# A change to a kernel

A Trainium2 kernel in raw Bass. Each change is traced through the code before it is run; then its result is given, and at the end why.

## The inputs

The reference program's inputs, by name, type and shape:

~~~text
L0_attn_x: float32 [8, 512, 256]
L0_attn_qkv_w: float32 [768, 256]
L0_attn_qkv_b: float32 [768]
L0_attn_w1w: float32 [64, 256]
L0_attn_w2w: float32 [64, 256]
L0_attn_r1w: float32 [64, 256]
L0_attn_r2w: float32 [64, 256]
L0_attn_memv_w: float32 [256, 256]
L0_attn_memv_b: float32 [256]
L0_attn_memg_w: float32 [16, 256]
L0_attn_memg_b: float32 [16]
L0_attn_mem_scale: float32 [16]
L0_attn_iter_mix: float32 []
L0_attn_out_w: float32 [256, 256]
L0_attn_out_b: float32 [256]
L0_attn_decay_logits: float32 [16]
L0_ffn_w1: float32 [4, 256, 1024]
L0_ffn_b1: float32 [4, 1024]
L0_ffn_w2: float32 [4, 1024, 256]
L0_ffn_b2: float32 [4, 256]
L0_ffn_wr: float32 [256, 4]
L0_ffn_br: float32 [4]
~~~

## The kernel

This version passes the check below. Parts that the changes do not touch are left out, as marked.

~~~python
from contextlib import ExitStack
import numpy as np
import concourse.bass as bass
from concourse import mybir
F32, F16, BF16, I32 = mybir.dt.float32, mybir.dt.float16, mybir.dt.bfloat16, mybir.dt.int32
ACT = mybir.ActivationFunctionType
ALU = mybir.AluOpType
AX = mybir.AxisListType
P = 128
B, T, D, H = 8, 512, 256, 16
DH = D // H
KC = D // P
C = T // P
NP2 = H // 2
NL = 6
W_SCALE = 64.0
# ... lines 17 to 20 left out
COL_END = 1296
LN_EPS = 1e-5
RSQRT_SEED = float(0x5F3759DF)
E, F = 4, 1024
N = B * T
# ... lines 26 to 30 left out
ROW = D + 4
BLOCKS = N // P
GROUPS = [(0, 8), (8, 16), (16, 24), (24, 28), (28, BLOCKS)]
CHUNK = 1024
RAW_B = range(4, 10)
CHUNKS = 4
def stages_of_a_step():
    shorter = {
# ... lines 39 to 51 stand in the diff
        13: [],
    }
    maxima = {1: 3, 2: 5, 3: 6, 4: 2, 5: 3, 6: 6, 7: 5, 8: 5, 9: 3, 10: 2}
    order, piece, top = [], 0, 0
    for n in range(14):
        scores = [("scores", piece + q) for q in range((4, 4, 2)[n % 3] if n < 12 else 0)]
        piece += len(scores)
# ... lines 59 to 64 left out
        lists = [x for x in (scores, tops, shorter[n], values) if x]
# ... lines 66 to 71 left out
    def after(stage, *more):
        at = order.index(stage) + 1
        order[at:at] = more
    for n in range(12):
        last = (4, 8, 10)[n % 3] + 10 * (n // 3) - 1
        after(("scores", last), ("mask", n))
    after(("lines_in", 3), ("exterior", 0), ("exterior", 1))
    for n in range(2, 9):
        after(("scores", 8 + n), ("exterior", n))
# ... lines 81 to 89 stand in the diff
        self.k, self.a, self.b = k, a, b
    def __add__(self, m):
        return Count(self.k, self.a, self.b + m)
# ... lines 93 to 128 left out
def attention_and_ffn(nc, x_tok, x_tr, w_proj, qk_bias, v_bias, mem_bias, gate_bias, mem_scale, iter_mix, decay_logits, w_out,
                      out_bias, w_route, b_route, w_1, b_1, w_2, b_2, out):
    ctx = ExitStack()
    with ctx:
        sb = lambda name, shape, dt: ctx.enter_context(nc.sbuf_tensor(name, shape, dt))
        ps = lambda name: ctx.enter_context(nc.psum_tensor(name, [P, 512], F32))
        sem = lambda name: ctx.enter_context(nc.semaphore(name))
# ... lines 136 to 161 left out
        w_stage, _ = carve(arena_b, 0, (KC, COL_END), F32)
# ... lines 163 to 171 left out
        w_ffn, _ = carve(arena_a, 0, (E * CHUNKS * 2 * CHUNK,), F16)
        w_by_expert = w_ffn.rearrange("p (e w) -> p e w", e=E)
        w_raw, _ = carve(arena_a, 2 * 4 * CHUNK, (E * CHUNKS, CHUNK), F32)
# ... lines 175 to 216 left out
        before = sb("before", [P, P], BF16)
# ... lines 218 to 220 left out
        mem_b = sb("mem_b", [P, D], F32)
# ... lines 222 to 224 left out
        out_b = sb("out_b", [P, D], F32)
# ... lines 226 to 239 left out
        res_of = [sb(f"res{n}", [P, C, ROW], F32) for n in range(2)]
# ... lines 241 to 267 left out
        mean_var = sb("mean_var", [P, C, 2], F32)
        rs = sb("rs", [P, 4, C], F32)
# ... lines 270 to 296 left out
        flip_ready, flip_done = map(sem, ("flip_ready", "flip_done"))
        small_in, w_in, w_rest_in, const_in, act_const, w_hi_done, dve_const, decay_set, decay_chain, tab_out, tab_in, rows_init = map(sem, (
            "small_in", "w_in", "w_rest_in", "const_in", "act_const", "w_hi_done", "dve_const", "decay_set", "decay_chain", "tab_out", "tab_in", "rows_init"))
        ident_set, masks_set, zeroed, route_set, fill_set, fill_out = map(sem, (
            "ident_set", "masks_set", "zeroed", "route_set", "fill_set", "fill_out"))
        x_in, xhi_done, xlo_done = map(sem, ("x_in", "xhi_done", "xlo_done"))
        qk_ready, qk_hi, qk_lo = map(sem, ("qk_ready", "qk_hi", "qk_lo"))
        rows_in = [sem(f"rows_in{m}") for m in range(2)]
        rows_out = [sem(f"rows_out{m}") for m in range(4)]
        sm_ready, mt_ready, sm_read, maxes_done, mrow_done, mrow_in = map(sem, ("sm_ready", "mt_ready", "sm_read", "maxes_done", "mrow_done", "mrow_in"))
        st_ready, exp_done, masked, pv_done, o_evac = map(sem, ("st_ready", "exp_done", "masked", "pv_done", "o_evac"))
        vm_ready, v_done, mv_done, ln_ready, ln_done = map(sem, (
            "vm_ready", "v_done", "mv_done", "ln_ready", "ln_done"))
        pool_chain, dve_chain_n, dve_chain_m, dve_chain_t, dve_chain_o, dve_chain_g, dve_chain_s = map(sem, (
            "pool_chain", "dve_chain_n", "dve_chain_m", "dve_chain_t", "dve_chain_o", "dve_chain_g", "dve_chain_s"))
        sq_done, ninv_done, outer_done, cs_ready, cs_read, memarg_done, memexp_done = map(sem, (
            "sq_done", "ninv_done", "outer_done", "cs_ready", "cs_read", "memarg_done", "memexp_done"))
        ot_ready, ot_read, z_done, zt_ready, zt_done, op_ready, y_done = map(sem, (
# ... lines 315 to 324 stand in the diff
        gb_done, gb_hi_done, gb_lo_done, c_ready, c_read, base_done = map(sem, (
            "gb_done", "gb_hi_done", "gb_lo_done", "c_ready", "c_read", "base_done"))
        rows_x_in = [sem(f"rows_x_in{n}") for n in range(2)]
        xt_ready, xt_hi_s, xt_lo_s, row_info, u_ready, gelu_done, ghi_done, hid_done = map(sem, (
            "xt_ready", "xt_hi_s", "xt_lo_s", "row_info", "u_ready", "gelu_done", "ghi_done", "hid_done"))
        y_ready, y_read, yg_done, added, b1_set, f_chain = map(sem, ("y_ready", "y_read", "yg_done", "added", "b1_set", "f_chain"))
        fin_in = [sem(f"fin_in{n}") for n in range(len(GROUPS))]
        fin_stats, fin_chain, fin_done, fin_done_pool, out_s = map(sem, ("fin_stats", "fin_chain", "fin_done", "fin_done_pool", "out_s"))
# ... lines 333 to 336 left out
        N_TABLES = 2 * (T - 1).bit_length()
        block = ctx.enter_context(nc.Block())
        stages = stages_of_a_step()
# ... lines 340 to 346 stand in the diff
            for stage, n in stages:
                if parts.get(stage, c) and stage in mine:
                    mine[stage](n)
        def schedule(eng, step):
            step(0, 0, True, False, False)
            step(1, 1, True, True, False)
            with eng.Fori(0, (B - 4) // 2) as k:
                step(Count(k, 2, 2), 0, True, True, True)
                step(Count(k, 2, 3), 1, True, True, True)
            step(B - 2, 0, True, True, True)
            step(B - 1, 1, True, True, True)
            step(B, 0, False, True, True)
            step(B + 1, 1, False, False, True)
# ... lines 360 to 373 left out
        def half(t):
            return t // 2 if isinstance(t, int) else Count(t.k, t.a // 2, t.b // 2)
# ... lines 376 to 378 left out
        def later(i, n):
            return (i if isinstance(i, int) else i.b) >= n
# ... lines 381 to 383 left out
        def _(sp):
# ... lines 385 to 395 left out
            sp.dma_start(mem_b[:, :], bc(mem_bias, D)).then_inc(const_in, 16)
            sp.dma_start(gate_b[:, :], bc(gate_bias, H)).then_inc(const_in, 16)
            sp.dma_start(mem_s[:, :], bc(mem_scale, H)).then_inc(const_in, 16)
            sp.dma_start(out_b[:, :], bc(out_bias, D)).then_inc(const_in, 16)
# ... lines 400 to 424 left out
            def load_residual(b, par):
                sp.dma_start(res_of[par][:, :, 0:D], x_tok[bass.ds(value(b), 1), :, :, :].rearrange("o p c d -> p (o c) d")).then_inc(res_in[par], 16)
            def rows_to_dram(a):
# ... lines 428 to 430 left out
                for m in range(4):
                    sp.wait_ge(qk_lo, n_of(4 * a + m + 1))
                    rows, order = ((q_rows, (1, 0)), (k_rows, (0, 1)))[m // 2]
                    for n, part in enumerate(order):
                        sp.dma_start(rows[m % 2, 16 * n:16 * n + 16, :, :].rearrange("d j t -> j d t"), qk_parts[:, m, part, :]).then_inc(rows_out[m], 16)
# ... lines 436 to 454 left out
            def step(i, par, ab, c, t):
                if isinstance(i, int) and i == B:
                    sp.wait_ge(st_ready, 40 * (B - 1))
                    for m in (0, 1):
                        load_weights(m)
                    sp.wait_ge(ln_ready, 4 * B)
                    sp.wait_ge(xlo_done, B)
                    for m in range(4):
                        sp.wait_ge(rows_out[m], 32 * B)
                    sp.wait_ge(z_done, 4 * (B - 1))
# ... lines 465 to 467 left out
                if ab:
                    if not later(i, 1):
# ... lines 470 to 474 left out
                if t:
                    b = i - 2
                    sp.wait_ge(x1_done, n_of(4 * b + 4))
                    sp.dma_start(sums[bass.ds(value(b * T), T), :].rearrange("(c p) d -> p c d", p=P), res_of[par][:, :, 0:D]).then_inc(x1_out_s, 16)
                if ab and before_end(i, 1):
                    rows_to_dram(i + 1)
                    if not later(i, 1):
                        const_row_of_keys(1)
                    rows_from_dram(i + 1, 1 - par, 0)
                if isinstance(i, int) and i == B:
                    sp.wait_ge(cs_ready, 6 * B)
# ... lines 486 to 491 left out
                    if before_end(i, 1):
                        rows_from_dram(i + 1, 1 - par, 1)
                if ab:
# ... lines 495 to 501 stand in the diff
            load_x(1)
            rows_to_dram(0)
            sp.wait_ge(rows_init, 64)
            const_row_of_keys(0)
# ... lines 506 to 512 stand in the diff
                first = sp.value_load(tab_i[0:1, 1, bass.ds(value(t), 1)], min_val=0, max_val=E * REGION - ROWS)
                sp.dma_start(rows_x[par], slots[bass.ds(first, ROWS), :].rearrange("(r p) d -> p r d", p=P)).then_inc(rows_x_in[par], 16)
            def tile(t, par, up, down):
# ... lines 516 to 535 left out
        def _(pool):
# ... lines 537 to 556 left out
            def powers_of_decays():
                pool.wait_ge(decay_set, 2)
                n, done = 1, 0
                while n < T:
# ... lines 561 to 565 left out
                    pool.wait_ge(decay_chain, done)
# ... lines 567 to 570 left out
            def later_constants():
# ... lines 572 to 587 left out
                pool.tensor_scalar(fillers[:, :, D:D + 1], lane[:, 0:2].unsqueeze(2), float(N), None, ALU.add).then_inc(fill_set, 1)
# ... lines 589 to 592 left out
            def step(i, par, ab, c, t):
# ... lines 594 to 602 left out
                def split_next(_):
                    if later(i, 1):
                        split_x(i + 1, 1 - par)
                def mask(n):
# ... lines 607 to 617 left out
                def exterior(n):
# ... lines 619 to 622 left out
                    if n < 6:
# ... lines 624 to 626 left out
                        pool.tensor_tensor(dst[:, :, at:at + m], two[:, :, first + 1:4],
                                           one[:, :, first:first + 1].broadcast_to([P, nl, m]), ALU.mult).then_inc(pool_chain, 1)
                    elif n == 6:
                        before_it(6)
                        pool.tensor_tensor(ln, ta, tb, ALU.subtract).then_inc(pool_chain, 1)
                    elif n == 7:
# ... lines 633 to 637 left out
                def own(n):
                    if n == 0:
                        pool.wait_ge(ninv_done, n_of(b + 1))
                        if not later(i, 2):
                            pool.wait_ge(fill_out, 16 * (E + 1))
                        pool.tensor_tensor(t2[:, 0, :, :], lines[:, 0, :, :], ninv[:, 0, :].unsqueeze(2).broadcast_to([P, H * C, NL]),
                                           ALU.mult).then_inc(pool_chain, 1)
                    elif n < 5:
                        if n == 1:
                            before_it(9)
                            if later(i, 2):
                                pool.wait_ge(cs_ready, n_of(6 * b))
                        pool.tensor_tensor(outer[:, :, n - 1, :].rearrange("p h (a e) -> p h a e", a=NL),
                                           by_line(lines)[:, :, n - 1, :].unsqueeze(3).broadcast_to([P, H, NL, NL]),
                                           by_line(t2)[:, :, n - 1, :].unsqueeze(2).broadcast_to([P, H, NL, NL]), ALU.mult).then_inc(pool_chain, 1)
                    else:
                        dst, source, add = ((C, C - 1, 0), (C + 1, C, 1))[(n - 5) // 2]
                        before_it(8 + n)
                        if n % 2:
                            pool.tensor_tensor(outer[:, :, dst, :], outer[:, :, source, :],
                                               delta[:, :].unsqueeze(2).broadcast_to([P, H, NL * NL]), ALU.mult).then_inc(pool_chain, 1)
# ... lines 659 to 680 stand in the diff
            split_x(1, 1)
            later_constants()
            schedule(pool, step)
            def tile(t, par, up, down):
                if down:
                    for m in range(2):
                        pool.wait_ge(yg_done, n_of(2 * (t - 1) + m + 1))
                        if m == 0 and later(t, 2):
# ... lines 689 to 692 left out
            pool.wait_ge(x1_out_s, 16 * B)
            ffn_schedule(pool, tile)
            for g, (first, end) in enumerate(GROUPS):
                pool.wait_ge(fin_chain, 14 * (g + 1))
                for n in of_pool(range(first, end)):
                    pool.tensor_scalar(fin[:, n, :], fin[:, n, :], rs_f[:, 1, n:n + 1], shift_f[:, n:n + 1], ALU.mult, ALU.add).then_inc(fin_done_pool, 1)
# ... lines 699 to 704 stand in the diff
            def split_x(a, par):
                act.wait_ge(x_in, n_of(16 * a + 16))
                act.activation(x_hi[par][:, :, 2:], x_f[:, :, :], ACT.Copy).then_inc(xhi_done, 1)
            split_x(0, 0)
            act.wait_ge(w_in, 16)
            act.activation(w_hi[:, :, 0:COL_VM], w_stage[:, :, 0:COL_VM], ACT.Copy, scale=W_SCALE).then_inc(w_hi_done, 1)
            def weights(n):
# ... lines 712 to 715 left out
                if n == 6:
                    act.wait_ge(st_ready, 40 * B)
                act.activation(w_ffn[:, 2 * CHUNK * n:2 * CHUNK * n + CHUNK], raw_chunks(n)[:, 0, :], ACT.Copy, scale=W_SCALE).then_inc(whi_done, 1)
            def queries(a, m):
                act.wait_ge(qk_ready, n_of(4 * a + m + 1))
                if later(a, 1):
                    act.wait_ge(rows_out[m], n_of(32 * a))
                act.activation(qk_parts[:, m, 0, :], ms_ps[m % 2][:, :], ACT.Identity, bias=qk_b[:, m:m + 1]).then_inc(qk_hi, 1)
            def step(i, par, ab, c, t):
                def split_next(_):
                    if later(i, 1):
                        act.wait_ge(ln_ready, n_of(4 * i))
                    split_x(i + 1, 1 - par)
                def values_in(n):
                    b = i - 1
                    act.wait_ge(vm_ready, n_of(4 * b + n + 1))
                    if n == 0 and not later(i, 2):
                        act.wait_ge(route_set, 21)
                    if n == 0 and later(i, 2):
                        act.wait_ge(pv_done, n_of(12 * b))
                    act.activation(v_aug[:, n, :, 0:DH], ms_ps[0][:, 0:D].rearrange("p (h d) -> p h d", d=DH), ACT.Copy,
                                   scale=1.0 / W_SCALE).then_inc(v_done, 1)
                    act.activation(mv_of[1 - par][:, n, :], ms_ps[0][:, D:2 * D], ACT.Copy, scale=1.0 / W_SCALE).then_inc(mv_done, 1)
                res = res_of[par]
                def normalise(n):
# ... lines 741 to 746 stand in the diff
                def z_rows(n):
                    b = i - 2
                    act.wait_ge(zt_ready, n_of(4 * b + n + 1))
                    act.activation(z_t[:, n, :, :], ms_ps[n % 2][:, 0:D].rearrange("p (k t) -> p k t", k=KC), ACT.Copy).then_inc(zt_done, 1)
                def x1_rows(n):
# ... lines 752 to 754 left out
                def lines_out(n):
                    b = i - 1
                    if n == 0 and later(i, 2):
# ... lines 758 to 761 left out
                    act.activation(gate_raw[:, place_of(n), :], bank[:, 256:256 + H], ACT.Copy, scale=1.0 / W_SCALE)
                    act.activation(pts[:, :, :, place_of(n), :], bank[:, 0:256].rearrange("p (a h d) -> p a h d", a=4, d=4), ACT.Copy,
                                   scale=1.0 / W_SCALE).then_inc(ln_done, 1)
                def exps(piece):
# ... lines 766 to 769 left out
                    if q % 4 == 0 and (n >= 3 or later(i, 2)):
                        act.wait_ge(pv_done, n_of(12 * b + n - 2))
                    act.activation(probs[:, q, :], st_ps[piece % 2][:, :], ACT.Exp, scale=SCORE_SCALE).then_inc(exp_done, 1)
                def o_out(n):
# ... lines 774 to 777 left out
                    if g == 0 and later(i, 2):
                        act.wait_ge(ot_ready, n_of(4 * b))
                    act.activation(o_t[:, g, :], pv_ps[:, :], ACT.Copy).then_inc(o_evac, 1)
                def gate_exps(_):
                    act.wait_ge(gate_arg, n_of(i - 1))
                    act.activation(gk[:, 1, :], gk[:, 0, :], ACT.Exp).then_inc(gate_exp, 1)
                def maxima_rows(_):
                    for p in range(2):
                        act.wait_ge(mt_ready, n_of(2 * i + p + 1))
                        if p == 0 and later(i, 1):
                            act.wait_ge(mrow_in, n_of(32 * i))
                        act.activation(max_row[:, p, :], sm_ps[1 + p][0:32, 0:P], ACT.Copy, scale=-1.0 / M_SCALE).then_inc(mrow_done, 1)
# ... lines 790 to 796 stand in the diff
            act.wait_ge(w_rest_in, 16)
            act.activation(w_hi[:, :, COL_VM:], w_stage[:, :, COL_VM:], ACT.Copy, scale=W_SCALE).then_inc(w_hi_done, 1)
            act.wait_ge(dve_const, 3)
            for m in range(4):
# ... lines 801 to 806 stand in the diff
            act.activation(gelu_warm[:, :], gb[:, 0:1], ACT.Gelu)
            def rows_high(t, par):
                act.wait_ge(xt_ready, n_of(t + 1))
                if later(t, 2):
                    act.wait_ge(u_ready, n_of(HC * (t - 1)))
                act.activation(xt_hi[par], ms_ps[0][:, :].rearrange("p (k t) -> p k t", k=KC), ACT.Copy).then_inc(xt_hi_s, 1)
            def tile(t, par, up, down):
                if up:
                    act.wait_ge(b1_set, n_of(t + 1))
                    for hc in range(HC):
                        act.wait_ge(u_ready, n_of(HC * t + hc + 1))
                        if hc >= 4 or later(t, 1):
                            act.wait_ge(hid_done, n_of(HC * t + hc - 3))
                        act.activation(g_32[:, hc % 4, :], u_bank(hc)[:, 0:ROWS], ACT.Gelu, bias=b1_now[:, par, hc:hc + 1],
                                       scale=1.0 / W_SCALE).then_inc(gelu_done, 1)
# ... lines 822 to 825 left out
            for g, (first, end) in enumerate(GROUPS):
                act.wait_ge(fin_chain, 14 * (g + 1))
                for n in of_act(range(first, end)):
                    act.activation(fin[:, n, :], fin[:, n, :], ACT.Identity, bias=shift_f[:, n:n + 1], scale=rs_f[:, 1, n:n + 1]).then_inc(fin_done, 1)
        @block.tensor
        def _(pe):
# ... lines 832 to 840 left out
            def step(i, par, ab, c, t):
# ... lines 842 to 859 left out
                def values_in(n):
# ... lines 861 to 869 left out
                def scores(piece):
# ... lines 871 to 890 left out
                def values(n):
                    b, g, cls = i - 1, n // 3, n % 3
                    pe.wait_ge(masked, n_of(12 * b + n + 1))
                    if n == 0:
                        pe.wait_ge(v_done, n_of(4 * b + 4))
                        if not later(i, 2):
                            pe.wait_ge(bias_done, 1)
# ... lines 898 to 940 left out
                def maxima_to_rows(_):
                    pe.wait_ge(maxes_done, n_of(4 * i + 4))
                    for p in range(2):
                        pe.transpose(sm_ps[1 + p][0:32, 0:P], maxes[:, 32 * p:32 * p + 32], ident[:, :]).then_inc(mt_ready, 1)
                def memory(q):
# ... lines 946 to 978 left out
                def x1_to_rows(n):
                    b, res = i - 2, res_of[par]
# ... lines 981 to 994 left out
                def rank(_):
                    b = i - 2
                    pe.wait_ge(rank_in, n_of(b + 1))
# ... lines 998 to 1002 left out
                    last.then_inc(rank_ready, 1)
# ... lines 1004 to 1029 left out
            def rows_of(t, par):
                pe.wait_ge(rows_x_in[par], n_of(16 * half(t) + 16))
# ... lines 1032 to 1083 left out
        def _(dve):
# ... lines 1085 to 1112 left out
            def deviation(mean_var, rs, k):
                var, y, h, u = (rs[:, n, :] for n in range(4))
                if k == 0:
                    return dve.tensor_scalar(var, mean_var[:, :, 1], LN_EPS, None, ALU.add)
                if k == 1:
                    return dve.tensor_scalar(h.bitcast(I32), var.bitcast(I32), 1, None, ALU.arith_shift_right)
                if k == 2:
                    return dve.tensor_scalar(y.bitcast(I32), h.bitcast(I32), -1.0, RSQRT_SEED, ALU.mult, ALU.add)
                if k == 3:
                    return dve.tensor_scalar(var, var, -0.5, None, ALU.mult)
                if k % 3 == 1:
                    return dve.tensor_tensor(u, y, y, ALU.mult)
                if k % 3 == 2:
                    return dve.tensor_tensor(h, u, var, ALU.mult)
                return dve.scalar_tensor_tensor(y, h, 1.5, y, ALU.add, ALU.mult)
            def weights(n):
# ... lines 1129 to 1132 left out
            def queries(a, m):
                dve.wait_ge(qk_hi, n_of(4 * a + m + 1))
                dve.scalar_tensor_tensor(qk_parts[:, m, 1, :], ms_ps[m % 2][:, :], qk_b[:, m:m + 1], qk_parts[:, m, 0, :],
# ... lines 1136 to 1142 stand in the diff
                    ins.then_inc(dve_chain_t, 1)
                def t_wait():
# ... lines 1145 to 1152 stand in the diff
                    b = i - 2
                    if part == 0:
                        for n in range(C):
                            dve.wait_ge(y_done, n_of(4 * b + n + 1))
                            t_chain(dve.bn_stats(bst[:, n, :], res[:, n, 0:D]))
                        for n in range(C):
                            dve.wait_ge(dve_chain_t, n_of(NT * b + n + 1))
# ... lines 1160 to 1169 stand in the diff
                NR = 19
                rl = [0]
                def r_chain(ins):
                    rl[0] += 1
                    ins.then_inc(lg_chain, 1)
                def r_wait():
                    dve.wait_ge(lg_chain, n_of(NR * (i - 2) + rl[0]))
                def choose(_):
                    b = i - 2
                    dve.wait_ge(lg_ready, n_of(b + 1))
                    dve.tensor_tensor(lg[:, :, :], ms_ps[0][:, 0:C * E].rearrange("p (n e) -> p n e", e=E),
                                      b_r[:, :].unsqueeze(1).broadcast_to([P, C, E]), ALU.add).then_inc(lg_done, 1)
                    dve.wait_ge(lg_done, n_of(b + 1))
                    for e in range(E - 1):
                        one = lg[:, :, e:e + 1].broadcast_to([P, C, E - 1 - e])
# ... lines 1185 to 1187 left out
                    r_chain(dve.tensor_reduce(place[:, :, :], beaten[:, :, :, :], AX.X, ALU.add))
                    r_wait()
                    dve.tensor_scalar(taken[:, :, :], place[:, :, :], 2.0, None, ALU.is_lt).then_inc(rank_in, 1)
# ... lines 1191 to 1193 left out
                    r_chain(dve.tensor_tensor(picked[:, :, :, :], chosen[:, :, :, :], lg[:, :, :].unsqueeze(1).broadcast_to([P, 2, C, E]), ALU.mult))
                    r_wait()
                    r_chain(dve.tensor_reduce(lk[:, :, :], picked[:, :, :, :], AX.X, ALU.add))
                    r_wait()
                    dve.tensor_tensor(gk[:, 0, :], lk[:, 1, :], lk[:, 0, :], ALU.subtract).then_inc(gate_arg, 1)
                    r_chain(dve.tensor_copy(res[:, :, D], token[:, :]))
                    r_chain(dve.tensor_tensor(picked[:, 0, :, :], chosen[:, 0, :, :], iota_e[:, :].unsqueeze(1).broadcast_to([P, C, E]), ALU.mult))
# ... lines 1201 to 1203 left out
                def place_rows(_):
                    b = i - 2
                    dve.wait_ge(rank_ready, n_of(b + 1))
                    dve.tensor_tensor(slot_f[:, :, :], ms_ps[1][:, 0:C * E].rearrange("p (n e) -> p n e", e=E),
                                      first_free[:, :].unsqueeze(1).broadcast_to([P, C, E]), ALU.add).then_inc(rank_read, 1)
                    dve.wait_ge(rank_read, n_of(2 * b + 1))
                    dve.tensor_tensor(first_free[:, :], first_free[:, :], ms_ps[1][:, C * E:(C + 1) * E], ALU.add).then_inc(rank_read, 1)
                    dve.wait_ge(gate_exp, n_of(b + 1))
# ... lines 1212 to 1215 left out
                    r_chain(dve.tensor_tensor(res[:, :, D + 1], gk[:, 1, :], gk[:, 0, :], ALU.mult))
                    r_wait()
                    dve.tensor_tensor(res[:, :, D + 2], gk[:, 0, :], res[:, :, D + 1], ALU.subtract)
                    dve.wait_ge(rank_read, n_of(2 * b + 2))
                    r_chain(dve.tensor_tensor(picked[:, :, :, :], chosen[:, :, :, :], slot_f[:, :, :].unsqueeze(1).broadcast_to([P, 2, C, E]), ALU.mult))
                    r_wait()
                    dve.tensor_reduce(slot_k[:, :, :], picked[:, :, :, :], AX.X, ALU.add).then_inc(slot_done, 1)
                    dve.wait_ge(slot_done, n_of(b + 1))
                    dve.tensor_copy(slot_i[:, par, :, :], slot_k[:, :, :]).then_inc(routed, 1)
                    assert rl[0] == NR, rl
                def maxima(piece):
                    dve.wait_ge(sm_ready, n_of(40 * i + piece + 1))
                    dve.tensor_reduce(maxes_of_blocks[:, piece // 5, piece % 5, :], sm_ps[piece % 3][:, :].rearrange("p (m s) -> p m s", s=P),
                                      AX.X, ALU.max).then_inc(sm_read, 1)
                def maxima_of_rows(_):
                    dve.wait_ge(sm_read, n_of(40 * i + 40))
                    if later(i, 1):
                        dve.wait_ge(mt_ready, n_of(2 * i))
                    by_tile = maxes[:, :].rearrange("p (a j n) -> p a j n", a=2, n=C)
                    by_piece = maxes_of_blocks[:, :, :, :].rearrange("p j q m -> p q j m")
                    halves = maxes_of_blocks[:, :, 4, :].rearrange("p j (a m) -> p a j m", a=2)
# ... lines 1237 to 1243 stand in the diff
                    dve.wait_ge(sq_done, n_of(b + 1))
                    if not later(i, 2):
                        dve.wait_ge(tab_in, 16 * N_TAB_IN)
                    dve.tensor_reduce(n2[:, :, :].rearrange("p a l -> p (a l)"), t1[:, :, :, :].rearrange("p a l d -> p (a l) d"), AX.X, ALU.add).then_inc(dve_chain_n, 1)
# ... lines 1248 to 1260 left out
                def memory(q):
# ... lines 1262 to 1267 left out
                    dve.tensor_tensor(mr[:, 0:nl, :, :], ms_ps[q % 2][:, 0:nl * 36].rearrange("p (l a e) -> p l a e", a=NL, e=NL),
                                      lines[:, 1, l0:l0 + nl, ::-1].unsqueeze(2).broadcast_to([P, nl, NL, NL]), ALU.mult).then_inc(cs_read, 1)
                    dve.wait_ge(cs_read, n_of(6 * b + q + 1))
                    m_chain(dve.tensor_reduce(rdm[:, l0:l0 + nl, :], mr[:, 0:nl, :, :], AX.X, ALU.add))
                NS, NG = 9, 5
                def memory_scores(b):
# ... lines 1274 to 1282 left out
                    s_chain(dve.tensor_reduce(s12[:, 0, :], rp, AX.X, ALU.add))
# ... lines 1284 to 1286 left out
                    s_chain(dve.tensor_reduce(s12[:, 1, :], rp, AX.X, ALU.add))
# ... lines 1288 to 1293 left out
                    s_chain(dve.tensor_tensor(sg[:, 0, :].rearrange("p (h c) -> p h c", c=C), s12[:, 0, :].rearrange("p (h c) -> p h c", c=C),
                                              mem_s[:, :].unsqueeze(2).broadcast_to([P, H, C]), ALU.mult))
                    dve.wait_ge(ln_done, n_of(4 * b + 4))
                    s_chain(dve.tensor_tensor(sg[:, 1, :].rearrange("p (h c) -> p c h", c=C), gate_raw[:, :, :],
                                              gate_b[:, :].unsqueeze(1).broadcast_to([P, C, H]), ALU.add))
                    s_wait()
                    dve.tensor_scalar(sg[:, :, :], sg[:, :, :], -85.0, None, ALU.max).then_inc(memarg_done, 1)
                def o_out(n):
# ... lines 1302 to 1306 left out
                    dve.tensor_tensor(zs[:, n, :].rearrange("p (h d) -> p h d", d=DH), ot[:, :, 0:DH],
                                      rec[:, n, :].unsqueeze(2).broadcast_to([P, H, DH]), ALU.mult).then_inc(ot_read, 1)
                def z(n):
# ... lines 1310 to 1316 stand in the diff
                    b, links = i - 2, [0]
                    def g_link(ins):
                        links[0] += 1
# ... lines 1320 to 1325 left out
                    g_link(dve.tensor_reduce(gated[:, :], sg2[:, 0, :].rearrange("p (h c) -> p c h", c=C), AX.X, ALU.add))
                    g_link(dve.tensor_scalar(gated[:, :], gated[:, :], 1.0 / H, None, ALU.mult))
                    assert links[0] == NG
                run({"first_weights": weights, "weights": weights, "queries": lambda m: queries(i + 1, m), "projection": residual,
                     "layernorm": layernorm_1, "logits": choose, "rank": place_rows, "norms": norms, "maxima": maxima, "maxima_rows": maxima_of_rows, "memory": memory,
                     "memory_scores": lambda _: memory_scores(i - 2), "memory_gates": gates,
                     "last_memory_scores": lambda _: memory_scores(i - 1), "o_tokens": o_out, "z": z}, i, ab, c, t)
            for m in range(4):
                queries(0, m)
# ... lines 1335 to 1337 left out
            dve.tensor_tensor(out_b[:, :], out_b[:, :], pv_ps[:, 0:D], ALU.add).then_inc(bias_done, 1)
# ... lines 1339 to 1397 left out
            dve.tensor_tensor(base, base, c_sum[:, :].unsqueeze(1).broadcast_to([P, E, D]), ALU.add).then_inc(base_done, 1)
# ... lines 1399 to 1404 left out
            def bias_for(t, par):
                if later(t, 2):
                    dve.wait_ge(gelu_done, n_of(HC * (t - 1)))
                dve.tensor_copy(b1_now[:, par, :].unsqueeze(1), b1_all[:, expert_of(t), :]).then_inc(b1_set, 1)
# ... lines 1409 to 1411 left out
            def tile(t, par, up, down):
                def row_gates():
                    dve.wait_ge(rows_x_in[par], n_of(16 * half(t) + 16))
# ... lines 1415 to 1467 left out
            def deviations(g):
                first, end = GROUPS[g]
                mean_var, rs = mean_var_f[:, first:end, :], rs_f[:, :, first:end]
                for k in range(14):
# ... lines 1472 to 1475 left out
                    if k < 13:
                        deviation(mean_var, rs, k).then_inc(fin_chain, 1)
                    else:
                        dve.scalar_tensor_tensor(shift_f[:, first:end], mean_var[:, :, 0], -1.0, rs[:, 1, :], ALU.mult, ALU.mult).then_inc(fin_chain, 1)
# ... lines 1480 to 1525 left out
~~~

## The check

Each version is built for the chip and then run in the instruction-level simulator with its race detector on. The run must end, and the outputs must be finite and agree with the reference within bounds. A version can fail by a data race, a semaphore race, a deadlock, NaN or inf, wrong values, a read of memory that it has not written, or a refusal by the build. The simulator fills memory that was never written with NaN and refuses most reads of bytes that still belong to an earlier tile.

## Change 1, to the kernel above

~~~diff
--- before.py
+++ after.py
@@ -39,13 +39,13 @@
         0: [("o_tokens", 0), ("o_tokens", 1), ("o_tokens", 2), ("memory_scores", 0), ("o_tokens", 3), ("values_in", 0)],
         1: [("memory_gates", 0), ("values_in", 1), ("lines_in", 0), ("values_in", 2), ("lines_in", 1), ("values_in", 3), ("z", 0), ("z", 1), ("lines_in", 2)],
         2: [("z", 2), ("lines_in", 3), ("z", 3), ("weights", 6), ("weights", 7), ("split", 0), ("z_rows", 0), ("z_rows", 1), ("z_rows", 2)],
-        3: [("z_rows", 3), ("weights", 8), ("projection", 0), ("projection", 1), ("weights", 9), ("projection", 2), ("projection", 3), ("nothing", 0), ("layernorm", 0), ("weights", 10)],
-        4: [("queries", 0), ("layernorm", 1), ("queries", 1), ("layernorm", 2), ("norms", 0), ("queries", 2), ("layernorm", 3)],
-        5: [("layernorm", 4), ("queries", 3), ("layernorm", 5), ("layernorm", 6), ("layernorm", 7), ("weights", 11), ("weights", 12), ("nothing", 1)],
-        6: [("first_weights", 0), ("normalise", 0), ("normalise", 1), ("normalise", 2), ("x1_rows", 0), ("x1_rows", 1), ("first_weights", 1), ("normalise", 3)],
-        7: [("x1_rows", 2), ("x1_rows", 3), ("first_weights", 2), ("weights", 13)],
-        8: [("logits", 0), ("memory", 0), ("memory", 1), ("first_weights", 3)],
-        9: [("gates", 0), ("rank", 0), ("weights", 14), ("weights", 15), ("nothing", 2), ("nothing", 3), ("memory", 2), ("memory", 3)],
+        3: [("z_rows", 3), ("weights", 8), ("projection", 0), ("projection", 1), ("weights", 9), ("projection", 2), ("projection", 3), ("nothing", 0), ("layernorm", 0), ("layernorm", 1), ("weights", 10)],
+        4: [("queries", 0), ("seed", 0), ("queries", 1), ("layernorm", 2), ("norms", 0), ("queries", 2), ("layernorm", 3)],
+        5: [("normalise", 0), ("queries", 3), ("normalise", 1), ("normalise", 2), ("x1_rows", 0), ("normalise", 3), ("x1_rows", 1), ("weights", 11), ("weights", 12), ("nothing", 1)],
+        6: [("first_weights", 0), ("x1_rows", 2), ("x1_rows", 3), ("first_weights", 1), ("logits", 0)],
+        7: [("first_weights", 2), ("gates", 0), ("weights", 13)],
+        8: [("rank", 0), ("memory", 0), ("memory", 1), ("first_weights", 3)],
+        9: [("weights", 14), ("weights", 15), ("nothing", 2), ("nothing", 3), ("memory", 2), ("memory", 3)],
         10: [("first_weights", 4), ("memory", 4), ("first_weights", 5), ("maxima_rows", 0)],
         11: [("memory", 5)],
         12: [("last_memory_scores", 0)],
@@ -81,9 +81,11 @@
     after(("mask", 4), ("own", 0))
     for n in range(1, 9):
         after(("scores", 18 + n), ("own", n))
-    after(("mask", 9), ("value_bias", 0))
-    after(("mask", 10), ("row_bias", 0))
-    after(("mask", 11), *(("scatter", n) for n in range(2 * C)))
+    for n in range(C):
+        after(("scores", 27 + n), ("value_bias", n))
+        after(("scores", 36 + n), ("row_bias", n))
+    for n in range(2 * C):
+        after(("scores", 32 + n), ("scatter", n))
     return order
 class Count:
     def __init__(self, k, a, b):
@@ -315,10 +317,12 @@
             "ot_ready", "ot_read", "z_done", "zt_ready", "zt_done", "op_ready", "y_done"))
         res_in = [sem(f"res_in{n}") for n in range(2)]
         bias_ready, bias_done, mvb_done, norm_ready = map(sem, ("bias_ready", "bias_done", "mvb_done", "norm_ready"))
+        var_done, seed_log, seed_done = map(sem, ("var_done", "seed_log", "seed_done"))
         res_done, x1_done, x1_out_s, x1t_ready, x1t_done, lg_ready, lg_done = map(sem, (
             "res_done", "x1_done", "x1_out_s", "x1t_ready", "x1t_done", "lg_ready", "lg_done"))
-        rank_in, rank_ready, rank_read, gate_arg, gate_exp, routed, scattered, lg_chain = map(sem, (
-            "rank_in", "rank_ready", "rank_read", "gate_arg", "gate_exp", "routed", "scattered", "lg_chain"))
+        scattered = [sem(f"scattered{n}") for n in range(2)]
+        rank_in, rank_ready, rank_read, gate_arg, gate_exp, routed, lg_chain = map(sem, (
+            "rank_in", "rank_ready", "rank_read", "gate_arg", "gate_exp", "routed", "lg_chain"))
         slot_done, key_const = map(sem, ("slot_done", "key_const"))
         raw_in = [sem(f"raw_in{m}") for m in range(2 * E)]
         whi_done, wlo_done, ffn_const, table_done = map(sem, ("whi_done", "wlo_done", "ffn_const", "table_done"))
@@ -340,7 +344,7 @@
         def run(mine, i, ab, c, t):
             at = i if isinstance(i, int) else None
             parts = {"maxima": ab, "maxima_rows": ab, "queries": ab and at != B - 1, "split": ab and at != B - 1, "flip": at == 0, "first_weights": at == B, "weights": at == B + 1, "nothing": at == B + 1}
-            for stage in ("o_tokens", "memory_gates", "z", "z_rows", "projection", "layernorm", "normalise", "x1_rows", "logits", "gates", "rank"):
+            for stage in ("o_tokens", "memory_gates", "z", "z_rows", "projection", "layernorm", "seed", "normalise", "x1_rows", "logits", "gates", "rank"):
                 parts[stage] = t
             parts["scatter"] = t
             parts["memory_scores"], parts["last_memory_scores"] = t and at != B + 1, at == B
@@ -495,7 +499,7 @@
                     if t:
                         sp.wait_ge(x1_out_s, n_of(16 * (i - 1)))
                         sp.wait_ge(x1t_ready, n_of(4 * (i - 1)))
-                        sp.wait_ge(scattered, n_of(128 * (i - 1)))
+                        sp.wait_ge(scattered[par], n_of(128 * half(i)))
                         n_of.stand(i)
                     load_residual(i, par)
             sp.wait_ge(xlo_done, 1)
@@ -506,7 +510,8 @@
             for m in range(2):
                 rows_from_dram(0, 0, m)
             schedule(sp, step)
-            sp.wait_ge(scattered, 128 * B)
+            for done in scattered:
+                sp.wait_ge(done, 64 * B)
             sp.wait_ge(fill_out, 16 * (E + 1))
             sp.wait_ge(table_done, 2)
             def load_rows(t, par):
@@ -659,22 +664,24 @@
                         else:
                             pool.tensor_tensor(outer[:, :, dst, :], outer[:, :, dst, :], outer[:, :, add, :],
                                                ALU.add).then_inc(pool_chain if n == 6 else outer_done, 1)
-                def value_bias(_):
-                    pool.wait_ge(mv_done, n_of(4 * b + 4))
+                def value_bias(n):
+                    if n == 0:
+                        pool.wait_ge(mv_done, n_of(4 * b + 4))
                     mv = mv_of[1 - par]
-                    pool.tensor_tensor(mv[:, :, :], mv[:, :, :], mem_b[:, :].unsqueeze(1).broadcast_to([P, C, D]), ALU.add).then_inc(mvb_done, 1)
-                def row_bias(_):
-                    if not later(i, 2):
-                        pool.wait_ge(bias_done, 1)
-                    pool.wait_ge(res_in[1 - par], n_of(16 * half(b) + 16))
+                    pool.tensor_tensor(mv[:, n, :], mv[:, n, :], mem_b[:, :], ALU.add).then_inc(mvb_done, 1)
+                def row_bias(n):
+                    if n == 0:
+                        if not later(i, 2):
+                            pool.wait_ge(bias_done, 1)
+                        pool.wait_ge(res_in[1 - par], n_of(16 * half(b) + 16))
                     res = res_of[1 - par]
-                    pool.tensor_tensor(res[:, :, 0:D], res[:, :, 0:D], out_b[:, :].unsqueeze(1).broadcast_to([P, C, D]), ALU.add).then_inc(res_done, 1)
+                    pool.tensor_tensor(res[:, n, 0:D], res[:, n, 0:D], out_b[:, :], ALU.add).then_inc(res_done, 1)
                 def scatter(n):
                     if n == 0:
                         pool.wait_ge(routed, n_of(i - 1))
                         n_of.stand(i)
                     pool.indirect_dma_start(slots, bass.IndirectOffsetOnAxis(ap=slot_i[:, par, n // C, n % C:n % C + 1], axis=0),
-                                            res_of[par][:, n % C, :], None).then_inc(scattered, 16)
+                                            res_of[par][:, n % C, :], None).then_inc(scattered[par], 16)
                 run({"split": split_next, "mask": mask, "exterior": exterior, "own": own, "value_bias": value_bias, "row_bias": row_bias,
                      "scatter": scatter}, i, ab, c, t)
             powers_of_decays()
@@ -699,6 +706,7 @@
         @block.scalar
         def _(act):
             n_of = Counter(act)
+            act.preload_act_table_set("natural_log_exp_and_others")
             act.wait_ge(small_in, 32)
             act.activation(h_tmp[:, 1:2], h_tmp[:, 0:1], ACT.Exp, scale=-1.0).then_inc(act_const, 1)
             act.activation(alpha[:, 1:2], alpha[:, 0:1], ACT.Exp, scale=-1.0).then_inc(act_const, 1)
@@ -741,6 +749,11 @@
                     if n == 0:
                         act.wait_ge(norm_ready, n_of(i - 1))
                     act.activation(res[:, n, 0:D], res[:, n, 0:D], ACT.Identity, bias=shift[:, n:n + 1], scale=rs[:, 1, n:n + 1]).then_inc(x1_done, 1)
+                def seed(_):
+                    act.wait_ge(var_done, n_of(i - 1))
+                    act.activation(rs[:, 2, :], rs[:, 0, :], ACT.Ln).then_inc(seed_log, 1)
+                    act.wait_ge(seed_log, n_of(i - 1))
+                    act.activation(rs[:, 1, :], rs[:, 2, :], ACT.Exp, scale=-0.5).then_inc(seed_done, 1)
                 def flip_out(h):
                     act.wait_ge(flip_ready, h + 1)
                     act.activation(decay_t[:, h, :], st_ps[h % 2][:, 0:2 * P], ACT.Copy).then_inc(flip_done, 1)
@@ -790,7 +803,7 @@
                 def memory_gates(_):
                     act.wait_ge(memarg_done, n_of(i - 1))
                     act.activation(sg2[:, :, :], sg[:, :, :], ACT.Exp, scale=-1.0).then_inc(memexp_done, 1)
-                run({"first_weights": weights, "weights": weights, "split": split_next, "values_in": values_in, "normalise": normalise,
+                run({"first_weights": weights, "weights": weights, "split": split_next, "values_in": values_in, "seed": seed, "normalise": normalise,
                      "queries": lambda m: queries(i + 1, m), "flip": flip_out, "z_rows": z_rows, "x1_rows": x1_rows, "lines_in": lines_out,
                      "scores": exps, "values": o_out, "gates": gate_exps, "maxima_rows": maxima_rows,
                      "memory_gates": memory_gates}, i, ab, c, t)
@@ -801,6 +814,7 @@
                 queries(0, m)
             act.wait_ge(const_in, 16 * N_CONST_IN)
             act.activation(gb[:, :], b1_all[:, :, :].rearrange("p e c -> p (e c)"), ACT.Gelu).then_inc(gb_done, 1)
+            act.preload_act_table_set("natural_log_exp_and_others")
             act.wait_ge(gb_done, 1)
             act.activation(gb_hi[:, :], gb[:, :], ACT.Copy).then_inc(gb_hi_done, 1)
             schedule(act, step)
@@ -1136,7 +1150,7 @@
                                          ALU.add, ALU.subtract).then_inc(qk_lo, 1)
             def step(i, par, ab, c, t):
                 res = res_of[par]
-                NT = 2 * C + 4 + 9
+                NT = 2 * C + 3
                 tl = [0]
                 def t_chain(ins):
                     tl[0] += 1
@@ -1145,8 +1159,7 @@
                     dve.wait_ge(dve_chain_t, n_of(NT * (i - 2) + tl[0]))
                 def residual(n):
                     b = i - 2
-                    if n == 0:
-                        dve.wait_ge(res_done, n_of(b + 1))
+                    dve.wait_ge(res_done, n_of(4 * b + n + 1))
                     dve.wait_ge(op_ready, n_of(4 * b + n + 1))
                     dve.tensor_tensor(res[:, n, 0:D], ms_ps[n % 2][:, 0:D], res[:, n, 0:D], ALU.add).then_inc(y_done, 1)
                 def layernorm_1(part):
@@ -1160,10 +1173,18 @@
                             n_of.stand(b)
                             t_chain(dve.bn_aggr(mean_var[:, n, :], bst[:, n, :]))
                         return
-                    for k in range(2 * part - 2, min(2 * part, 13)):
+                    var, y, h, u = (rs[:, n, :] for n in range(4))
+                    if part == 1:
                         t_wait()
-                        t_chain(deviation(mean_var, rs, k))
-                    if part == 7:
+                        dve.tensor_scalar(var, mean_var[:, :, 1], LN_EPS, None, ALU.add).then_inc(var_done, 1)
+                    elif part == 2:
+                        dve.wait_ge(seed_done, n_of(i - 1))
+                        t_chain(dve.tensor_tensor(u, y, y, ALU.mult))
+                        t_wait()
+                        t_chain(dve.scalar_tensor_tensor(h, u, -0.5, var, ALU.mult, ALU.mult))
+                    else:
+                        t_wait()
+                        t_chain(dve.scalar_tensor_tensor(y, h, 1.5, y, ALU.add, ALU.mult))
                         t_wait()
                         assert tl[0] == NT
                         dve.scalar_tensor_tensor(shift[:, :], mean_var[:, :, 0], -1.0, rs[:, 1, :], ALU.mult, ALU.mult).then_inc(norm_ready, 1)
@@ -1237,7 +1258,7 @@
                     dve.tensor_reduce(by_tile[:, :, :, 3], by_piece[:, 0:2, :, :], AX.X, ALU.max).then_inc(maxes_done, 1)
                     dve.tensor_reduce(by_tile[:, :, :, 2], by_piece[:, 2:4, :, 0:3], AX.X, ALU.max).then_inc(maxes_done, 1)
                     dve.tensor_reduce(by_tile[:, :, :, 1], halves, AX.X, ALU.max).then_inc(maxes_done, 1)
-                    dve.tensor_copy(by_tile[:, :, :, 0], by_piece[:, 2:4, :, 3]).then_inc(maxes_done, 1)
+                    dve.tensor_reduce(by_tile[:, :, :, 0], by_piece[:, 2:4, :, 3:4], AX.X, ALU.max).then_inc(maxes_done, 1)
                 def norms(_):
                     b = i - 1
                     NN = 3
@@ -1310,7 +1331,7 @@
                     b = i - 2
                     if n == 0:
                         dve.wait_ge(dve_chain_g, n_of(NG * (b + 1)))
-                        dve.wait_ge(mvb_done, n_of(b + 1))
+                        dve.wait_ge(mvb_done, n_of(4 * b + 4))
                     dve.wait_ge(ot_read, n_of(4 * b + n + 1))
                     dve.scalar_tensor_tensor(zs[:, n, :], mv_of[par][:, n, :], gated[:, place_of(n):place_of(n) + 1], zs[:, n, :], ALU.mult, ALU.add).then_inc(z_done, 1)
                 def gates(_):
~~~

### Trace

1. Hunks in order.
- Stage lists: `layernorm` shrinks to parts 0-3. `seed` is new in stage 4. `normalise`, `x1_rows`, `logits`, `gates` and `rank` move earlier, and `rank` now stands before `memory` 0 and 1.
- Pool placement: `value_bias` n after scores 27+n, `row_bias` n after scores 36+n, `scatter` n after scores 32+n.
- Semaphores: `var_done`, `seed_log`, `seed_done`, and `scattered` as two semaphores.
- `run`: `seed` follows `t`.
- SP: waits on `scattered[par]`, and a final wait on both.
- Pool: biases per row, with four increments a tile.
- ACT: two table preloads and the `seed` function.
- DVE: `NT`, `residual`, `layernorm_1`, one copy turned into a reduce, and the `mvb_done` count.

2. Is `dve_chain_t` counted right? `NT = 2 * C + 3` with C = 4 gives 11. Part 0 has 4 bn_stats and 4 bn_aggr, part 2 adds u and h, part 3 adds y, so 11. The part 1 add increments `var_done` instead. At i=2 the waits are 8 (part 1), 9 (before h), 10 (before y) and 11 (before shift). At i=9 the base is 77 and the last wait is 88 = 11*8. `assert tl[0] == NT` holds.

3. Are `rs` reads and writes ordered across ACT and DVE? DVE writes `rs[:, 0]` and increments `var_done`. ACT waits i-1 (1 at i=2, 8 at i=9), writes Ln to `rs[:, 2]`, waits `seed_log`, and writes Exp to `rs[:, 1]`. DVE waits `seed_done` before reading y. Its read of var is also covered, since `seed_done` follows ACT's wait on `var_done`. DVE writes h only after `seed_done`, when Exp has read slot 2.

4. What of reuse by the next tile? ACT overwrites slots 1 and 2. DVE's last read of h is before the y increment, waited at 11 before shift. Shift's read of y ends with `norm_ready`, which ACT waited on in the previous `normalise`. ACT's own reads of `rs[:, 1]` in that `normalise` precede through the x1 rows, which wait for `x1_done`. DVE overwrites slot 0 after the previous `seed_done`. The `shift` vector is rewritten after the previous logits were received by DVE, and those follow `normalise` through the x1 rows. These orders hold.

5. Does the value converge? Exp(-0.5 * Ln(var)) is the inverse root. Then u = y*y, h = -0.5*u*var, y = (h + 1.5)*y is one Newton step. The Trainium skill's ScalarE page measures exp at up to 165 ULP, about 1e-5 relative. One step squares such an error, so the loss of the other iterations is harmless. `LN_EPS` keeps Ln's argument above zero.

6. Activation tables: the set `natural_log_exp_and_others` holds both functions, and cheap ones such as Copy and Identity are in every set. Gelu runs before the second preload, and again only after the schedule. The name agrees with the skill's table.

7. Could `seed` deadlock? The common order is layernorm 0, 1, queries 0, seed, queries 1, layernorm 2, norms, queries 2, layernorm 3, then normalise 0. Each producer precedes its consumer. `seed` is enabled by `t`, as is `layernorm`, so steps 0 and 1 skip both and step 9 runs both.

8. Split `scattered`: each tile makes 8 DMAs of 16, so 128. At i=2, par 0, the wait is 128*1, for tile 0. At i=3, par 1, 128*1, for tile 1. At i=7, 128*3, for tiles 1, 3 and 5. In the loop Count(k,2,3) halves to Count(k,1,1). At the end each has 4*128 = 512 = `64 * B`. Can a later tile of the same parity feed an early wait? Its scatters wait for `routed`, which needs the reload of `res_of[par]`, issued after this wait. The count is unambiguous.

9. Pool order: scores 33 is followed by scatter 1 and then mask 9, since later `after` calls insert closer. So masks 9-11 now stand behind `routed`. `rank` is in stage 8, and scores 32 is in stage 9. The printed chain into `routed` is logits, `rank_in`, `rank_ready`, `gate_exp`, and none of it names mask 9. Scatter reads `res_of[par]`, while `row_bias` writes `res_of[1 - par]`. `fill_out` is waited in `own(0)` at i=1, before the first scatter at i=2.

10. `row_bias`: 4 increments a tile, and `residual` n waits 4b+n+1, with Pool issuing rows 0 to 3 in order. `value_bias`: `z` at tile b waits 4b+4, all rows. Row 0 carries the waits `mv_done` 4b+4 and `res_in`, and later rows follow it on the same queue. Is `mem_b` loaded when value_bias comes earlier? ACT waits all of `const_in` before the schedule, and `mv_done` comes after that. `out_b` is covered by `bias_done`. Shapes are [P, D] throughout, all in SBUF.

11. The reduce over `by_piece[:, 2:4, :, 3:4]` is [P,2,8,1] to [P,2,8], matching `by_tile[:, :, :, 0]`. A maximum of one element is a copy. It still increments `maxes_done`, so 4 a tile stands.

12. PSUM order: x1_rows after queries, and logits after x1_rows, keep their relative order. `rank` writes `ms_ps[1]`, and memory 1 also writes `ms_ps[1]`; these two have swapped. Formerly `rank` had to wait for memory 1's `cs_read`, and memory 3 for `rank_read`. Now memory 1 must wait for `rank_read` 2b+2, and a wait of `rank` on this step's memory 1 would hang. The deciding lines, 842-859, 946-978 and 998-1002, are left out. Printed `rank` shows only the wait on `rank_in`, and no hunk alters a PE bank wait. On DVE, `place_rows` is also before `memory` in the common order, so a wait taken from the stage order would be met. Nothing printed fixes a failure, yet this remains open.

13. Is `gates` early enough? logits in stage 6 yields `gate_arg`, `gates` in stage 7 yields `gate_exp`, and `rank` in stage 8 consumes it. The r_chain total 19 is unchanged.

14. Weighing: counts, handoffs and shapes in the printed lines agree. The riskiest new access is ACT's write of `rs[:, 1, :]` read by DVE, closed by `dve.wait_ge(seed_done, n_of(i - 1))`. The chief doubt is the rank and memory swap on `ms_ps[1]`: a hang if `rank` carries a fixed wait on memory, or a race if memory 1 lacks one. The forecast is a pass, with that doubt left in the number.

Verdict before the run: it passes the check (chance of passing: 66 in 100).

### Result

The version passed the check. It also gave the right result on a Trainium2 chip.

## Why change 1 passed

A near version failed with a semaphore race:

~~~text
SemaphoreRace: Pool (I-1092) increments semaphore 191:scattered from 128 to 144 and is not ordered after SP (I-339)'s wait for it >= 128, which can be met by Pool (I-955) (incremented it to 16), Pool (I-958) (incremented it to 32), Pool (I-965) (incremented it to 48), Pool (I-968) (incremented it to 64), Pool (I-971) (incremented it to 80), Pool (I-978) (incremented it to 96), Pool (I-987) (incremented it to 112), Pool (I-991) (incremented it to 128) and also by Pool (I-958) (incremented it to 32), Pool (I-965) (incremented it to 48), Pool (I-968) (incremented it to 64), Pool (I-971) (incremented it to 80), Pool (I-978) (incremented it to 96), Pool (I-987) (incremented it to 112), Pool (I-99 [cut]
~~~

From that version to this one:

~~~diff
--- before.py
+++ after.py
@@ -321,6 +321,7 @@
         res_done, x1_done, x1_out_s, x1t_ready, x1t_done, lg_ready, lg_done = map(sem, (
             "res_done", "x1_done", "x1_out_s", "x1t_ready", "x1t_done", "lg_ready", "lg_done"))
-        rank_in, rank_ready, rank_read, gate_arg, gate_exp, routed, scattered, lg_chain = map(sem, (
-            "rank_in", "rank_ready", "rank_read", "gate_arg", "gate_exp", "routed", "scattered", "lg_chain"))
+        scattered = [sem(f"scattered{n}") for n in range(2)]
+        rank_in, rank_ready, rank_read, gate_arg, gate_exp, routed, lg_chain = map(sem, (
+            "rank_in", "rank_ready", "rank_read", "gate_arg", "gate_exp", "routed", "lg_chain"))
         slot_done, key_const = map(sem, ("slot_done", "key_const"))
         raw_in = [sem(f"raw_in{m}") for m in range(2 * E)]
@@ -499,5 +500,5 @@
                         sp.wait_ge(x1_out_s, n_of(16 * (i - 1)))
                         sp.wait_ge(x1t_ready, n_of(4 * (i - 1)))
-                        sp.wait_ge(scattered, n_of(128 * (i - 1)))
+                        sp.wait_ge(scattered[par], n_of(128 * half(i)))
                         n_of.stand(i)
                     load_residual(i, par)
@@ -510,5 +511,6 @@
                 rows_from_dram(0, 0, m)
             schedule(sp, step)
-            sp.wait_ge(scattered, 128 * B)
+            for done in scattered:
+                sp.wait_ge(done, 64 * B)
             sp.wait_ge(fill_out, 16 * (E + 1))
             sp.wait_ge(table_done, 2)
@@ -680,5 +682,5 @@
                         n_of.stand(i)
                     pool.indirect_dma_start(slots, bass.IndirectOffsetOnAxis(ap=slot_i[:, par, n // C, n % C:n % C + 1], axis=0),
-                                            res_of[par][:, n % C, :], None).then_inc(scattered, 16)
+                                            res_of[par][:, n % C, :], None).then_inc(scattered[par], 16)
                 run({"split": split_next, "mask": mask, "exterior": exterior, "own": own, "value_bias": value_bias, "row_bias": row_bias,
                      "scatter": scatter}, i, ab, c, t)
~~~

The easiest place to break is SP's wait before `load_residual(i, par)`, which overwrites rows that the scatters still read. Pool used to issue a tile's scatters after mask 11, behind `row_bias`. Its `pool.wait_ge(res_in[1 - par], ...)` needs the load that SP issues after its previous scatter wait, so the next tile's increments came after that wait.

The change puts scatter 0 after scores 32 and `row_bias` 0 after scores 36. Tile 1's first scatters need only `routed` and a residual loaded at step 1. On the near version's single `scattered`, the message has Pool (I-1092) raise 128 to 144, unordered with SP (I-339)'s wait for 128; as the ninth increment of 16, with eight a tile, it is tile 1's first scatter. Its 16 could stand in for one of tile 0's, and the reload could meet a live scatter.

`scattered[par]` removes that: `scattered[0]` is next raised by tile 2. Its scatters need its residual, loaded only after SP's wait. Step 3's `row_bias` on Pool waits for that load too. The rule, that other increments must not be able to meet a wait, comes from the message. The Trainium skill's DMA page gives the chip reason: two DMAs in flight on one semaphore can fill each other's count. The near version on a chip: not run.

The trace in hindsight. The forecast was right. Step 8 decided it: the waits of 128, 128 and 384, the final 512, and the closing fact that a later tile of the same parity cannot scatter before its residual is reloaded. Step 9 saw the scatters move ahead of the last masks but did not say that they also passed `row_bias`, which is why one semaphore no longer sufficed. Step 12 rested on left-out PE lines: the waits around `rank` and `memory` on `ms_ps[1]` were guessed. The simulator pass settles that they neither hang nor race there; the chip result shows only that the output was right.

To carry over. When DMAs are issued earlier on a queue, check whether they pass a wait that kept the next tile's increments behind another engine's wait on the same semaphore. If they do, check that each later raise of a parity's own semaphore is ordered after that wait or after the increments that the wait counts.
